# Two gated cross-attention and two mixture-of-experts layers with layer norms

A Trainium2 kernel in raw Bass, and a series of changes to it. Each change is traced through the code, then its result is given.

The kernel runs two cross-attention layers and two expert layers over 512 tokens, held as four tiles of 128 partitions, with one instruction stream per engine. The PE writes every product into the eight-bank PSUM tensor `bank`, ACT and the DVE read the banks back into SBUF, and the Pool engine prepares biases, masks and index rows. In the last layer a shared expert uses the bank pairs in `SHB`, while each of 16 routed experts works on a 128-column window of `gate_ps`, `up_ps` and `down_ps`, which are banks 0-1, 6-7 and 2-3. All order between engines comes from explicit semaphores, and `link` makes an engine wait for its own previous instruction.

## The inputs

The reference program's inputs, by name, type and shape:

~~~text
x: float32 [2, 256, 128]
ctx_1024: float32 [2, 512, 128]
g_xattn: float32 [2]
g_ffn: float32 [2]
L0_xattn_Wq: float32 [128, 128]
L0_xattn_bq: float32 [128]
L0_xattn_Wk: float32 [128, 128]
L0_xattn_bk: float32 [128]
L0_xattn_Wv: float32 [128, 128]
L0_xattn_bv: float32 [128]
L0_xattn_Wo: float32 [128, 128]
L0_xattn_bo: float32 [128]
L0_ffn_gate_w: float32 [8, 128]
L0_ffn_ln_w: float32 [128]
L0_ffn_ln_b: float32 [128]
L0_ffn_fc1s: float32 [8, 512, 128]
L0_ffn_b1s: float32 [8, 512]
L0_ffn_fc2s: float32 [8, 128, 512]
L0_ffn_b2s: float32 [8, 128]
L1_xattn_W_Q: float32 [128, 128]
L1_xattn_b_Q: float32 [128]
L1_xattn_W_K: float32 [128, 128]
L1_xattn_b_K: float32 [128]
L1_xattn_W_V: float32 [128, 128]
L1_xattn_b_V: float32 [128]
L1_xattn_W_O: float32 [128, 128]
L1_xattn_b_O: float32 [128]
L1_ffn_router_w: float32 [16, 128]
L1_ffn_gate_up_proj: float32 [16, 128, 256]
L1_ffn_down_proj: float32 [16, 128, 128]
L1_ffn_shared_gate_w: float32 [512, 128]
L1_ffn_shared_up_w: float32 [512, 128]
L1_ffn_shared_down_w: float32 [128, 512]
~~~

## The kernel

This version passes the check below. Parts that the changes do not touch are left out, as marked.

~~~python
from contextlib import ExitStack
import concourse.bass as bass
from concourse import mybir
P = 128
D = 128
NB = 2
SQ = 256
SK = 512
T = NB * SQ
NT = T // P
KC = SK // P
H = 16
DH = D // H
EPS = 1e-5
SCALE = DH ** -0.5
E0 = 8
CAP0 = T // E0
FF0 = 512
FC0 = FF0 // P
PR0 = E0 * CAP0 // P
HE = 2 * E0
HT = T // 2
MEMBER = 256
E1 = 16
F1 = 128
WIN = 128
LAST = T - WIN
PLACES = T + WIN
WIDE = PLACES + WIN
PC1 = PLACES // P
MORE = T // WIN
SF = 512
SFC = SF // P
TERMS = [(i, j) for i in range(3) for j in range(3)]
NROW = len(TERMS) * DH
GH = 4
ZROW = 64
MROW = 96
KROWS = MROW + 2 * GH
HPE = 8
NG = H // GH
UNITS = NB * NG
C_VEC = 0
V_BQ, V_BK, V_BV, V_LNW, V_LNB, V_BQ1, V_BK1, V_BV1 = range(8)
C_B1 = 8
C_GATE = C_B1 + E0 * FC0
C_ROUT = C_GATE + E0
C_END = C_ROUT + E1
K_ID = 0
K_HE = K_ID + P
K_HS = K_HE + H
K_RANK = K_HS + H
K_WSEL = K_RANK + E1
K_TRI = K_WSEL + PR0 * 3 * E0
K_IOTA = K_TRI + P
K_ONE = K_IOTA + CAP0
K_END = K_ONE + P
LN_ORDER = [0, 1, 4, 2, 3]
def ln_done(k, i):
    return LN_ORDER.index(k) * NT + i + 1
ALU = mybir.AluOpType
ACT = mybir.ActivationFunctionType
AX_X = mybir.AxisListType.X
# ... lines 64 to 67 left out
def build(nc, x, small, consts, selq, onerows, gates, rows, ctxT, w0, w1, fc1T, fc2, b2, shGU, shD, gateup, down, kscr, qscr, out):
    with ExitStack() as ctx:
        def sb(name, shape, dt=F32):
            return ctx.enter_context(nc.sbuf_tensor(name, shape, dt))
        def sem(name):
            return ctx.enter_context(nc.semaphore(name))
        bank = ctx.enter_context(nc.psum_tensor("bank", [P, 8, 512], F32))
        krows = kscr.rearrange("p k s -> (p k) s").rearrange("(j d h) s -> j d h s", j=3, d=DH)
        qrows = nc.dram_tensor("q_rows", (3, DH, H, SQ), BF16).ap()
# ... lines 77 to 91 left out
        def vec(n):
            return small_sb[:, C_VEC + n:C_VEC + n + 1]
        arena = sb("arena", [P, 6 * NT * SK])
        def at(pos, n, pattern, dt=F32, **k):
            v = arena[:, pos:pos + n]
            return (v.bitcast(dt) if dt is not F32 else v).rearrange(pattern, **k)
        def view(n, pattern, **k):
            return at(n * NT * SK, NT * SK, pattern, **k)
# ... lines 100 to 128 left out
        def late_view(at, n, pattern, dt=F32, **k):
            v = late[:, at:at + n]
            return (v.bitcast(dt) if dt is not F32 else v).rearrange(pattern, **k)
# ... lines 132 to 214 left out
        L = {n: sem("load_" + n) for n in ("x", "small", "const", "const_b", "gates", "rows", "ctx", "selq", "selq_up", "w0", "w0_b", "ctx_b", "w1", "fc1", "fc2",
                                           "b2", "sh", "gu", "down")}
        S = {n: sem(n) for n in (
# ... lines 218 to 231 left out
        LN_MV = sem("ln_meanvar")
        LN_RS = sem("ln_rstd")
        RES = sem("residual")
        LN_N = sem("ln_normed")
        FIRSTB = [6, 2, 3, 4]
        PACKB = [None, None, 2, 3, 4, 5, 2, 3]
        TAILT, TAILO = 7, (6, 7)
        SHB = [2, 4, 0, 6]
        SELB = [2, 2, 3, 3, 4]
        SUMB = 5
        FINB = [2, 3, 6, 7]
        SCB = [6, 7, 0, 1]
        SUMB1 = [6] * (UNITS - 1) + [2]
        ROWB = [6, 7, 4, 5]
        HIDB = [0, 1, 6, 7]
        block = ctx.enter_context(nc.Block())
        @block.sync
        def _(sp):
            sp.dma_start(x_sb[:], x).then_inc(L["x"], 16)
            sp.dma_start(ctxT_sb[:, 0:SK], ctxT[:, 0:SK]).then_inc(L["ctx"], 16)
            sp.dma_start(ctxT_sb[:, SK:], ctxT[:, SK:]).then_inc(L["ctx_b"], 16)
            sp.dma_start(const_sb[:, K_RANK:], consts[:, K_RANK:]).then_inc(L["const_b"], 16)
            sp.dma_start(w1_sb[:], w1).then_inc(L["w1"], 16)
            sp.dma_start(selq_bf[:], selq).then_inc(L["selq"], 16)
            for half in range(2):
                sp.dma_start(selq_up[half * HPE * DH:(half + 1) * HPE * DH, :, :, :],
# ... lines 258 to 294 left out
        def _(pool):
            pool.dma_start(small_sb[:], small).then_inc(L["small"], 16)
            pool.dma_start(gates_sb[:], gates).then_inc(L["gates"], 16)
            pool.dma_start(rows_sb[:], rows).then_inc(L["rows"], 16)
            pool.dma_start(b2_sb[:], b2).then_inc(L["b2"], 16)
            gc = [0]
            def link(ins):
                gc[0] += 1
                ins.then_inc(S["gchain"], 1)
                pool.wait_ge(S["gchain"], gc[0])
            link(pool.memset(minus_half[:], -0.5))
            def ln_rstd(k, i):
                pool.wait_ge(LN_MV, ln_done(k, i + 1))
                pool.tensor_scalar(rstd[:, k, i:i + 2].unsqueeze(2), meanvar[:, k, i:i + 2, 1:2], EPS, None, ALU.add)\
                    .then_inc(S["gchain"], 1)
                gc[0] += 1
                pool.wait_ge(S["gchain"], gc[0])
                pool.tensor_tensor(rstd[:, k, i:i + 2], rstd[:, k, i:i + 2], minus_half[:, i:i + 2], ALU.pow)\
                    .then_inc(LN_RS, 2)
            def residual_bias(l, src):
                pool.wait_ge(S["tanh_done"], 1)
                pool.wait_ge(S["bias_sb"], l + 1)
                link(pool.tensor_scalar(gbias[:, l, :], bias[:, l, :], tanhg[:, l:l + 1], None, ALU.mult))
                if l:
                    pool.wait_ge(RES, (1 + 1) * NT)
                for i in range(NT):
                    pool.tensor_tensor(xb_sb[:, i, :], src[:, i, :], gbias[:, l, :], ALU.add).then_inc(S["xb"], 1)
            for i in (0, 2):
                ln_rstd(0, i)
# ... lines 324 to 327 left out
            link(pool.tensor_scalar(member[:], ident, float(-MEMBER), None, ALU.mult))
            pool.tensor_tensor(tri_member[:], member[:], const_sb[:, K_TRI:K_TRI + P], ALU.add).then_inc(S["consts_bf"], 1)
            pool.tensor_scalar(iota_bf[:], const_sb[:, K_IOTA:K_IOTA + CAP0], float(-MEMBER - 1), None, ALU.add)\
                .then_inc(S["consts_bf"], 1)
# ... lines 332 to 345 left out
            link(pool.tensor_scalar(minus_mean[:].unsqueeze(2), meanvar[:, 4, :, 0:1], -1.0, None, ALU.mult))
            pool.tensor_tensor(minus_mean[:], minus_mean[:], rstd[:, 4, :], ALU.mult).then_inc(S["yn_shift"], 1)
            pool.wait_ge(S["score_sb"], 1)
            pool.wait_ge(S["k1_hi"], NB)
# ... lines 350 to 365 left out
            for i in range(NT):
                if i == 0:
                    link(pool.tensor_scalar(xg[:], normed[1][:], tanhg[:, 2:3], None, ALU.mult))
                pool.tensor_tensor(xg[:, i, :], xg[:, i, :], res[0][:, i, :], ALU.add).then_inc(S["xg_sb"], 1)
            pool.wait_ge(S["kept_sb"], 1)
            pool.wait_ge(L["b2"], 16)
# ... lines 372 to 389 left out
            pool.iota(iota_places, [[1, PLACES]], base=0, channel_multiplier=0,
                      allow_small_or_imprecise_dtypes=True).then_inc(S["iota_places_set"], 1)
            pool.memset(zT[:, PLACES:WIDE], 0.0).then_inc(S["iota_places_set"], 1)
            pool.wait_ge(S["sigma_sb"], 1)
            for i in range(NT):
# ... lines 395 to 401 left out
        def _(pe):
            def mm(o, lhsT, rhs, start=True, stop=True, **k):
                return pe.matmul(o, lhsT, rhs, start=start, stop=stop, **k)
            def transpose(o, src, n=P):
                return pe.transpose(o, src, ident[0:n, 0:n])
            def keep_running(n, at_bank, at=0):
                for _ in range(n):
                    mm(bank[:, at_bank, at:T], zeros_bf, selq_bf[:].rearrange("p k h r -> p (k h r)")[:, at:T])
            def normed0_turned(i):
                pe.wait_ge(LN_N, 0 * NT + i + 1)
                transpose(bank[:, 4 + i // 2 * 2, i % 2 * P:(i % 2 + 1) * P], normed[0][:, i, :]).then_inc(S["nT0_ps"], 1)
            def keys0(b):
                mm(bank[:, b, :], w0_sb[:, 1, :], ctxT_sb[:, b * SK:(b + 1) * SK]).then_inc(S["k0_ps"], 1)
            def queries0(half):
                pe.wait_ge(S["nT0_sb"], 2 * half + 2)
                mm(bank[:, 2 + half, 0:SQ], w0_sb[:, 0, :], normedT[0][:, 2 * half:2 * half + 2, :].rearrange("p i t -> p (i t)"))\
                    .then_inc(S["q0_ps"], 2)
            def scores0(i):
                pe.wait_ge(S["k0_sb"], i // 2 + 1)
                pe.wait_ge(S["q0_sb"], i + 1)
                mm(bank[:, 4 + i, :], q0T[:, i, :], k0[:, i // 2, :]).then_inc(S["sc0_ps"], 1)
            def values0(b):
                for c in range(b * KC, (b + 1) * KC):
                    mm(bank[:, 2 + b, (c % KC) * P:(c % KC + 1) * P], ctxT_sb[:, c * P:(c + 1) * P],
                       w0_sb[:, 2, :]).then_inc(S["v0_ps"], 1)
            def probs0_turned(i):
                pe.wait_ge(S["probs0_sb"], i + 1)
                if i == 0:
                    pe.wait_ge(S["bias_sb"], 1)
                if i >= 2:
                    pe.wait_ge(S["v0_sb"], i - 1)
                for c in range(KC):
                    ins = transpose(bank[:, i, c * P:(c + 1) * P], probs0[:, i, c * P:(c + 1) * P])
                ins.then_inc(S["p0T_ps"], 1)
            def weighted0(i):
                pe.wait_ge(S["p0T_sb"], i + 1)
                pe.wait_ge(S["va0_sb"], KC * (i // 2 + 1))
                for c in range(KC):
                    ins = mm(bank[:, 4 + i, 0:H * (DH + 1)], probs0T[:, i, c * P:(c + 1) * P],
                             va0[:, (i // 2) * KC + c, :, :], start=c == 0, stop=c == KC - 1)
                ins.then_inc(S["pv0_ps"], 1)
            def attention0_turned(i):
                pe.wait_ge(S["att0"], i + 1)
                transpose(bank[:, i, 0:P], att[0][:, i, :, :]).then_inc(S["attT0_ps"], 1)
            def project0(i):
                pe.wait_ge(S["attT0_sb"], i + 1)
                mm(bank[:, 4 + i, 0:D], attT[0][:, i, :], w0_sb[:, 3, :]).then_inc(S["o0_ps"], 1)
            pe.wait_ge(S["quiet_set"], 1)
            for _ in range(11):
# ... lines 451 to 457 left out
            pe.wait_ge(L["ctx_b"], 16)
            keys0(1)
            queries0(0)
            normed0_turned(2)
            normed0_turned(3)
            scores0(0)
            queries0(1)
            scores0(1)
            scores0(2)
            pe.wait_ge(L["w0_b"], 16)
            values0(0)
            scores0(3)
            pe.wait_ge(S["bvcol_set"], 2)
            pe.wait_ge(L["rows"], 16)
            pe.wait_ge(L["const_b"], 16)
            mm(bank[:, 0, 0:D], bvcol[:, 0, :], w0_sb[:, 3, :], stop=False)
            mm(bank[:, 0, 0:D], const_sb[0:1, K_ONE:K_ONE + P], rows_sb[0:1, 0, :], start=False).then_inc(S["bias_ps"], 1)
            probs0_turned(0)
            values0(1)
            probs0_turned(1)
            weighted0(0)
            probs0_turned(2)
            weighted0(1)
            attention0_turned(0)
            probs0_turned(3)
            weighted0(2)
            project0(0)
            attention0_turned(1)
            weighted0(3)
            project0(1)
            attention0_turned(2)
            project0(2)
# ... lines 490 to 510 left out
            mm(bank[:, 6, 0:D], bvcol[:, 1, :], w1_sb[:, 3, :], stop=False)
            mm(bank[:, 6, 0:D], const_sb[0:1, K_ONE:K_ONE + P], rows_sb[0:1, 1, :], start=False).then_inc(S["bias_ps"], 1)
            pe.wait_ge(L["selq"], 16)
            keep_running(16, 7)
            pe.wait_ge(S["bias_sb"], 2)
            pe.wait_ge(S["edge_sb"], 1)
            transpose(bank[:, 6, 0:HE], edge[:].to_broadcast([HE, P]), HE).then_inc(S["edge_ps"], 1)
            keep_running(1, 7)
            mm(bank[:, 7, 0:T], zeros_bf, selq_bf[:].rearrange("p k h r -> p (k h r)")[:, 0:T], stop=False)
            def all_before(o, mask, k, n):
                mm(o.rearrange("p (i e) -> p i e", e=E0), ones_bf[:], mask[:, k, :].unsqueeze(1).to_broadcast([P, n, E0]),
                   start=False, stop=False)
# ... lines 523 to 533 left out
            def count_before(pb, mask, n):
                for i in range(NT):
                    o = bank[:, pb, i * n:(i + 1) * n]
                    for k in range(i):
                        mm(o, ones_bf[:], mask[:, k, :], start=k == 0, stop=False)
                    ins = mm(o, tri_bf[:], mask[:, i, :], start=i == 0)
                return ins
# ... lines 541 to 564 left out
            def hidden_rows(c):
                if c == 3:
                    pe.wait_ge(S["kept_sb"], 1)
                for u in range(2):
                    e = 2 * c + u
                    ins = mm(bank[u * CAP0:(u + 1) * CAP0, ROWB[c], :], yT[:, e * CAP0:(e + 1) * CAP0], fc1T_sb[:, e, :])
                ins.then_inc(S["fc1_ps"], 1)
            def hidden_turned(c):
                pe.wait_ge(S["fc1_sb"], c + 1)
                if c < 2:
                    pe.wait_ge(S["sel0T_sb"], c + 1)
                for f in range(FC0):
                    ins = transpose(bank[:, HIDB[c], f * P:(f + 1) * P], hid_rows[:, c, f * P:(f + 1) * P])
                ins.then_inc(S["hid_ps"], 1)
            def expert_out(c):
                pe.wait_ge(S["hidg_sb"], c + 1)
                if c < 2:
                    pe.wait_ge(S["sel0T_sb"], c + 3)
                for f in range(FC0):
                    for u in range(2):
                        ins = mm(bank[u * CAP0:(u + 1) * CAP0, 2 + c, 0:D], hidg[:, c, u, f, :],
                                 fc2_sb[:, 2 * c + u, f, :], start=f == 0, stop=f == FC0 - 1)
                ins.then_inc(S["fc2_ps"], 1)
# ... lines 588 to 601 left out
            for i in range(NT):
# ... lines 603 to 605 left out
                ins.then_inc(S["sc_ps"], 1)
            def normed2_turned(i, at_bank, col):
                pe.wait_ge(LN_N, 2 * NT + i + 1)
                return transpose(bank[:, at_bank, col:col + P], normed[2][:, i, :])
# ... lines 610 to 620 left out
            def next_ring():
# ... lines 622 to 630 left out
                return RING_BANK[n]
            def pack_part(h, part, at_bank, col):
                pick = selq_bf if h < HPE else selq_up
                return mm(bank[0:NROW, at_bank, col:col + SQ], pick[:, part, h % HPE, :], q3[:, part, 0:SQ],
                          start=part == 0, stop=part == 2)
# ... lines 636 to 646 left out
            def raw_scores(u, j, qt):
                b, g = divmod(u, NG)
                h = g * GH + j
                r = next_ring()
                mm(bank[:, r, :], qpack[0:NROW, b, h, qt * P:(qt + 1) * P], kpack[0:NROW, h, b * SK:(b + 1) * SK])\
                    .then_inc(S["ring_full"], 1)
            def max_rows(u):
                r = next_ring()
                pe.wait_ge(S["minus_max_set"], u + 1)
                for qt in range(2):
                    ins = mm(bank[MROW:KROWS, r, qt * P:(qt + 1) * P],
                             minus_max[:, u % 2, qt, :, :].rearrange("p k j -> p (k j)"), ident_bf[:])
                ins.then_inc(S["mrow_ps"], 1)
# ... lines 660 to 689 left out
            def out_rows(u):
                pe.wait_ge(S["outT1_sb"], u + 1)
                r = next_ring()
                for qt in range(2):
                    ins = transpose(bank[:, r, qt * P:(qt + 1) * P], outT1[:, u % 2, qt * P:(qt + 1) * P])
                ins.then_inc(S["ring_full"], 1)
# ... lines 696 to 753 left out
            def shared_gate_up(f, k, tokens):
                return mm(bank[:, SHB[f] + k, tokens], shGU_sb[:, k, f * P:(f + 1) * P],
                          normedT[3][:].rearrange("p i t -> p (i t)")[:, tokens])
# ... lines 757 to 760 left out
                    shared_gate_up(f, k, slice(0, SQ))
            keep_running(6, 1, SQ)
            for i in (2, 3):
                pe.wait_ge(LN_N, 3 * NT + i + 1)
                transpose(bank[:, TAILT, (i - 2) * P:(i - 1) * P], normed[3][:, i, :]).then_inc(S["nT3_ps"], 1)
            for i in range(NT):
                pe.wait_ge(S["nT3_sb"], i + 1)
                mm(bank[:, 6, i * E1:(i + 1) * E1], normedT[3][:, i, :], small_sb[:, C_ROUT:C_ROUT + E1])\
                    .then_inc(S["lg1_ps"], 1)
            pe.wait_ge(L["sh"], 32)
            def shared_in(f):
                for k in range(2):
                    ins = shared_gate_up(f, k, slice(SQ if f < 3 else 0, T))
                ins.then_inc(S["shg_ps"], 1)
            gate_ps, up_ps, down_ps = (bank[:, b:b + 2, :].rearrange("p b n -> p (b n)") for b in (0, 6, 2))
            def no_window(at_bank):
                for w, n in ((0, T), (1, WIDE - T)):
                    mm(bank[:, at_bank + w, 0:n], zeros_bf, selq_bf[:].rearrange("p k h r -> p (k h r)")[:, 0:n])
            def gate_up(e, at):
                for k, o in ((0, gate_ps), (1, up_ps)):
                    ins = mm(o[:, bass.ds(at, WIN)], gateup_sb[:, e, k * F1:(k + 1) * F1], zT[:, bass.ds(at, WIN)])
                return ins
            def project(e, at):
                return mm(down_ps[:, bass.ds(at, WIN)], down_sb[:, e, :], hid1[:, bass.ds(at, WIN)])
            def shared_down(i):
                for f in range(SFC):
                    ins = mm(bank[:, SUMB, i * P:(i + 1) * P], shh[:, f, i * P:(i + 1) * P], shD_sb[:, f, :],
                             start=f == 0, stop=f == SFC - 1)
                return ins
            def routed(over):
                def general(one):
                    for e in range(E1):
                        for k in range(MORE):
                            n = e * MORE + k
                            one(e, pe.value_load(general_int[0:1, n:n + 1], min_val=0, max_val=PLACES))
                def sel1_turned(i, chunks):
                    for c in chunks:
                        ins = pe.transpose(bank[:, SELB[c], :].bitcast(BF16)[:, (c % 2) * T + i * P:(c % 2) * T + (i + 1) * P],
                                           sel1[:, i, c * P:(c + 1) * P], ident_bf[:])
                    return ins
                def gathered(at_bank, col, tokens, part):
                    for i in range(NT):
                        ins = mm(bank[:, at_bank, col:col + tokens.stop - tokens.start], zn3[:, part, i, :], sel1[:, i, tokens],
                                 start=i == 0 and part == 0, stop=i == NT - 1 and part == 2)
                    return ins
                pe.wait_ge(S["shh_sb"], 1)
                for i in range(NT):
                    pe.wait_ge(S["sel1_sb"], i + 1)
                    ins = sel1_turned(i, range(PC1 - 1))
                ins.then_inc(S["sel1T_ps"], 1)
                pe.wait_ge(S["shh_sb"], 2)
                pe.wait_ge(S["zn_p"], 1)
                gathered(5, 0, slice(0, T), 0)
                for i in range(NT):
                    ins = sel1_turned(i, (PC1 - 1,))
                ins.then_inc(S["sel1T_ps"], 1)
                pe.wait_ge(S["zn_p"], 2)
                gathered(5, 0, slice(0, T), 1)
                pe.wait_ge(S["zn_p3"], 1)
                gathered(5, 0, slice(0, T), 2).then_inc(S["zT_ps"], 1)
                pe.wait_ge(S["shh_sb"], 3)
                no_window(0)
                pe.wait_ge(S["sel1T_sb"], PC1)
                for part in range(3):
                    ins = gathered(4, T // 2, slice(T, PLACES), part)
                ins.then_inc(S["zT_ps"], 1)
                pe.wait_ge(S["shh_sb"], SFC)
                no_window(6)
                pe.wait_ge(L["gu"], 32)
                pe.wait_ge(S["zT_sb"], 2)
                pe.wait_ge(S["iota_places_set"], 2)
                for e in range(E1 - 1):
                    gate_up(e, first[e])
                if over:
                    pe.wait_ge(S["general_set"], 1)
                    general(gate_up)
                gate_up(E1 - 1, first[E1 - 1]).then_inc(S["gu_ps"], 1)
                no_window(2)
                shared_down(0)
                shared_down(1)
                pe.wait_ge(L["down"], 16)
                pe.wait_ge(S["hid1_sb"], 1)
                for e in range(E1 - 1):
                    project(e, first[e])
                if over:
                    general(project)
                project(E1 - 1, first[E1 - 1]).then_inc(S["down_ps"], 1)
                shared_down(2)
                pe.wait_ge(S["moe1T_sb"], 1)
                for c in range(PC1):
                    ins = transpose(bank[:, c // KC, (c % KC) * P:(c % KC + 1) * P], moe1T[:, c * P:(c + 1) * P])
                ins.then_inc(S["moe1_ps"], 1)
                shared_down(3).then_inc(S["shd_ps"], 1)
                pe.wait_ge(S["moe1_sb"], 1)
                for i in range(NT):
                    for c in range(PC1):
# ... lines 857 to 881 left out
        def _(act):
            act.dma_start(const_sb[:, 0:K_RANK], consts[:, 0:K_RANK]).then_inc(L["const"], 16)
            act.dma_start(w0_sb[:, 0:2, :], w0[:, 0:2, :]).then_inc(L["w0"], 16)
            act.dma_start(w0_sb[:, 2:4, :], w0[:, 2:4, :]).then_inc(L["w0_b"], 16)
            act.wait_ge(S["quiet_set"], 1)
            act.activation(tanhg[:, 0:1], quiet[:, 0:1], ACT.Tanh)
            def copies(ps, sbs, dst, src):
                for i in range(NT):
                    act.wait_ge(S[ps], i + 1)
                    act.copy(dst(i), src(i)).then_inc(S[sbs], 1)
            act.wait_ge(L["small"], 16)
            for half in range(2):
# ... lines 894 to 897 left out
                act.activation(q0T[:, 2 * half:2 * half + 2, :].rearrange("p i t -> p (i t)"), bank[:, 2 + half, 0:SQ],
                               ACT.Identity, bias=vec(V_BQ)).then_inc(S["q0_sb"], 2)
            act.wait_ge(L["gates"], 16)
            act.activation(tanhg[:], gates_sb[:], ACT.Tanh).then_inc(S["tanh_done"], 1)
            def probabilities(i):
                act.wait_ge(S["shift0"], i + 1)
                act.activation(probs0[:, i, :], shifted[:, i, :], ACT.Exp, scale=SCALE).then_inc(S["probs0_sb"], 1)
            def probs0_copied(i):
                act.wait_ge(S["p0T_ps"], i + 1)
                act.copy(probs0T[:, i, :], bank[:, i, :]).then_inc(S["p0T_sb"], 1)
            def attention0_copied(i):
                act.wait_ge(S["attT0_ps"], i + 1)
                act.copy(attT[0][:, i, :], bank[:, i, 0:P]).then_inc(S["attT0_sb"], 1)
            def values0_copied(b):
                act.wait_ge(S["v0_ps"], (b + 1) * KC)
                act.copy(v0[:, b, :], bank[:, 2 + b, :]).then_inc(S["v0_sb"], 1)
            probabilities(0)
            probabilities(1)
            values0_copied(0)
            act.wait_ge(S["bias_ps"], 1)
            act.copy(bias[:, 0, :], bank[:, 0, 0:D]).then_inc(S["bias_sb"], 1)
            probabilities(2)
            probs0_copied(0)
            values0_copied(1)
            probabilities(3)
            probs0_copied(1)
            probs0_copied(2)
            attention0_copied(0)
            probs0_copied(3)
            for i in range(1, NT):
                attention0_copied(i)
            for b in range(NB):
                act.wait_ge(S["k1_ps"], b + 1)
                act.activation(k1[:, b * SK:(b + 1) * SK], bank[:, b, :], ACT.Identity, bias=vec(V_BK1))\
                    .then_inc(S["k1_sb"], 1)
            copies("nT1_ps", "nT1_sb", lambda i: normedT[1][:, i, :], lambda i: bank[:, 2 + i, 0:P])
# ... lines 934 to 939 left out
            act.wait_ge(L["const_b"], 16)
            act.copy(tri_bf[:], const_sb[:, K_TRI:K_TRI + P]).then_inc(S["consts_bf"], 1)
            act.copy(ones_bf[:], const_sb[:, K_ONE:K_ONE + P]).then_inc(S["consts_bf"], 1)
            act.copy(ident_bf[:], ident).then_inc(S["consts_bf"], 1)
            act.wait_ge(S["yn_shift"], 1)
# ... lines 945 to 956 left out
            for c in range(NB * KC):
                act.wait_ge(S["v1_ps"], KC * (c // KC + 1))
                act.copy(va1[:, c, :, 0:DH], bank[:, 2 + c // KC, (c % KC) * P:(c % KC + 1) * P]
                         .rearrange("p (h d) -> p h d", d=DH)).then_inc(S["va1_sb"], 1)
            act.wait_ge(S["bias_ps"], 2)
            act.copy(bias[:, 1, :], bank[:, 6, 0:D]).then_inc(S["bias_sb"], 1)
            act.wait_ge(S["sel0T_ps"], NT)
            for c in range(PR0):
# ... lines 965 to 976 left out
            def pack_head(h):
                act.wait_ge(S["qp_ps"], h + 1)
                act.copy(qpack[0:NROW, 0, h, :], bank[0:NROW, FIRSTB[h], 0:SQ]).then_inc(S["qpack_sb"], 1)
            def pack(pair):
                act.wait_ge(S["qp_ps"], 2 * pair + 2)
                act.copy(qpack[0:NROW, 0, 2 * pair:2 * pair + 2, :],
                         bank[0:NROW, PACKB[pair], :].rearrange("p (h t) -> p h t", h=2)).then_inc(S["qpack_sb"], 2)
# ... lines 984 to 988 left out
            for s in range(UNITS + 5):
                for j in range(GH):
# ... lines 991 to 1013 left out
                    if (s, j) == (0, 1):
                        act.wait_ge(S["q1_ps"], NT)
                        act.activation(q1[:, SQ:], bank[:, 5, 0:SQ], ACT.Identity, bias=vec(V_BQ1)).then_inc(S["q1_sb"], 2)
                    if 2 + s * GH + j < H // 2:
                        pack(2 + s * GH + j)
# ... lines 1019 to 1032 left out
            def shared_gate(f):
                act.wait_ge(S["shg_ps"], f + 1)
                act.activation(sgate[:, f, :], bank[:, SHB[f], :], ACT.Silu).then_inc(S["shg_sb"], 1)
            def sel1_copied(c):
                act.copy(sel1T[:, c, :], bank[:, SELB[c], :].bitcast(BF16)[:, (c % 2) * T:(c % 2 + 1) * T])\
                    .then_inc(S["sel1T_sb"], 1)
            shared_gate(0)
            shared_gate(1)
# ... lines 1041 to 1065 left out
        def _(dve):
            chain = [0]
            def link(ins):
                chain[0] += 1
                ins.then_inc(S["vchain"], 1)
                dve.wait_ge(S["vchain"], chain[0])
            def ln_stats(k, i, src):
                link(dve.bn_stats(stats[:, k, i, :], src))
                dve.bn_aggr(meanvar[:, k, i, :], stats[:, k, i, :]).then_inc(LN_MV, 1)
            def ln_apply(k, i):
                dve.wait_ge(LN_RS, ln_done(k, i))
                dve.tensor_scalar(normed[k][:, i, :], ln_in[k][:, i, :], meanvar[:, k, i, 0:1], rstd[:, k, i:i + 1],
                                  ALU.subtract, ALU.mult).then_inc(LN_N, 1)
            dve.memset(quiet[:], 0.0).then_inc(S["quiet_set"], 1)
            link(dve.memset(top[:], 0.0))
# ... lines 1081 to 1085 left out
            def masked_keys(b):
                dve.wait_ge(S["k0_ps"], b + 1)
                dve.scalar_tensor_tensor(
                    out=k0[:, b, :].rearrange("p (j h) -> p j h", h=H),
                    in0=bank[:, b, :].rearrange("p (j h) -> p j h", h=H), scalar=vec(V_BK),
                    in1=he.unsqueeze(1).to_broadcast([P, SK // H, H]), op0=ALU.add, op1=ALU.mult)\
                    .then_inc(S["k0_sb"], 1)
# ... lines 1093 to 1095 left out
            for l, v in ((0, V_BV), (1, V_BV1)):
                dve.tensor_copy(bvcol[:, l, :], vec(v).to_broadcast([P, P])).then_inc(S["bvcol_set"], 1)
            dve.wait_ge(L["const"], 16)
            masked_keys(0)
# ... lines 1100 to 1109 left out
            def attention0(i):
                dve.wait_ge(S["pv0_ps"], i + 1)
                pv = bank[:, 4 + i, 0:H * (DH + 1)].rearrange("p (h d) -> p h d", d=DH + 1)
                link(dve.reciprocal(rden0[:, i, :].unsqueeze(2), pv[:, :, DH:DH + 1]))
                dve.tensor_tensor(att[0][:, i, :, :], pv[:, :, 0:DH],
                                  rden0[:, i, :].unsqueeze(2).to_broadcast([P, H, DH]), ALU.mult).then_inc(S["att0"], 1)
            def residual0(i):
                dve.wait_ge(S["o0_ps"], i + 1)
                dve.wait_ge(S["xb"], i + 1)
                dve.scalar_tensor_tensor(out=res[0][:, i, :], in0=bank[:, 4 + i, 0:D], scalar=tanhg[:, 0:1],
                                         in1=xb_sb[:, i, :], op0=ALU.mult, op1=ALU.add).then_inc(RES, 1)
                dve.wait_ge(RES, 0 * NT + i + 1)
                ln_stats(1, i, res[0][:, i, :])
# ... lines 1123 to 1128 left out
            def stats_again(i):
                dve.wait_ge(LN_N, 1 * NT + i + 1)
                ln_stats(4, i, normed[1][:, i, :])
# ... lines 1132 to 1145 left out
            dve.tensor_tensor(score[:].rearrange("p (a h) e -> p h a e", h=2), ex[:].rearrange("p (h a) e -> p h a e", h=2),
                              sme[:].rearrange("p (h a) -> p h a", h=2).unsqueeze(3).to_broadcast([P, 2, NT // 2, E0]),
                              ALU.mult).then_inc(S["score_sb"], 1)
            dve.wait_ge(S["scT_ps"], 1)
            src = bank[0:HE, 5, 0:HT]
# ... lines 1151 to 1156 left out
            link(dve.tensor_tensor(pairmax[:], top[0:HE, :], other[0:HE, ::-1], ALU.max))
            dve.tensor_reduce(edge[:], pairmax[:], AX_X, ALU.min).then_inc(S["edge_sb"], 1)
            dve.wait_ge(S["edge_ps"], 1)
            by_half = score[:].rearrange("p (a h) e -> p h a e", h=2)
# ... lines 1161 to 1173 left out
            dve.wait_ge(S["yT_ps"], 1)
            dve.tensor_scalar(yT[:], bank[:, 4, :], vec(V_LNW), vec(V_LNB), ALU.mult, ALU.add).then_inc(S["yT_sb"], 1)
            dve.wait_ge(S["kept_ps"], 1)
            dve.wait_ge(L["const_b"], 16)
            link(dve.tensor_tensor(keptp[:], bank[:, 5, 0:PR0 * 3 * E0].rearrange("p (c k) -> p c k", k=3 * E0),
                                   const_sb[:, K_WSEL:K_WSEL + PR0 * 3 * E0].rearrange("p (c k) -> p c k", k=3 * E0),
                                   ALU.mult))
            dve.tensor_reduce(kept[:], keptp[:], AX_X, ALU.add).then_inc(S["kept_sb"], 1)
            dve.wait_ge(S["k3_sb"], 1)
            def rows_out(c):
                dve.wait_ge(S["fc1_ps"], c + 1)
                dve.tensor_copy(hid_rows[:, c, :], bank[:, ROWB[c], :]).then_inc(S["fc1_sb"], 1)
            def hidden(c):
                dve.wait_ge(S["hid_ps"], c + 1)
                dve.tensor_tensor(
                    hid[:, c, :, :, :].rearrange("p u f s -> p f u s"),
                    bank[:, HIDB[c], :].rearrange("p (f u s) -> p f u s", f=FC0, u=2),
                    small_sb[:, C_B1 + 2 * FC0 * c:C_B1 + 2 * FC0 * (c + 1)].rearrange("p (u f) -> p f u", u=2).unsqueeze(3)
                    .to_broadcast([P, FC0, 2, CAP0]), ALU.add).then_inc(S["hid_sb"], 1)
            rows_out(0)
            rows_out(1)
# ... lines 1195 to 1200 left out
            for c in range(PR0):
                dve.wait_ge(S["fc2_ps"], c + 1)
                dve.wait_ge(S["b2w_sb"], c + 1)
                dve.scalar_tensor_tensor(out=moe0[:, c, :], in0=bank[:, 2 + c, 0:D], scalar=kept[:, c:c + 1],
                                         in1=b2w[:, c, :], op0=ALU.mult, op1=ALU.add).then_inc(S["moe0_sb"], 1)
            for i in range(NT):
                dve.wait_ge(S["sc_ps"], i + 1)
                dve.wait_ge(S["xg_sb"], i + 1)
                dve.scalar_tensor_tensor(out=res[1][:, i, :], in0=bank[:, SCB[i], 0:D], scalar=tanhg[:, 2:3],
                                         in1=xg[:, i, :], op0=ALU.mult, op1=ALU.add).then_inc(RES, 1)
                dve.wait_ge(RES, 1 * NT + i + 1)
                ln_stats(2, i, res[1][:, i, :])
# ... lines 1213 to 1218 left out
            dve.wait_ge(S["q1_ps"], 2)
            dve.tensor_scalar(by_tile(q3[:, 0, t]), q_ps, vec(V_BQ1), None, ALU.add).then_inc(S["q3_sb"], 1)
            dve.wait_ge(S["q3_sb"], 1)
            dve.scalar_tensor_tensor(out=by_tile(q1r[:, t]), in0=q_ps, scalar=vec(V_BQ1), in1=by_tile(q3[:, 0, t]),
                                     op0=ALU.add, op1=ALU.subtract).then_inc(S["q1_sb"], 2)
            dve.wait_ge(S["q1_sb"], 2)
            dve.tensor_copy(q3[:, 1, t], q1r[:, t]).then_inc(S["q3_sb"], 1)
# ... lines 1226 to 1229 left out
            def residual3(i):
                dve.wait_ge(S["o1_ps"], max(i + 1, 2))
                dve.wait_ge(S["xb"], NT + i + 1)
                o = bank[:, 1, (2 + i) * P:(3 + i) * P] if i < 2 else bank[:, TAILO[i - 2], 0:D]
                dve.scalar_tensor_tensor(out=res[2][:, i, :], in0=o, scalar=tanhg[:, 1:2],
                                         in1=xb_sb[:, i, :], op0=ALU.mult, op1=ALU.add).then_inc(RES, 1)
                dve.wait_ge(RES, 2 * NT + i + 1)
                ln_stats(3, i, res[2][:, i, :])
            high_at = {}
            def unit_max(u):
                b, g = divmod(u, NG)
                return mx1[:, b * 2:b * 2 + 2, g * GH:(g + 1) * GH]
            def max_high(u):
                dve.wait_ge(S["ring_free"], MAXED[u])
                if u >= 2:
                    dve.wait_ge(S["mrow_ps"], u - 1)
                dve.tensor_scalar(minus_max[:, u % 2, :, 0, :], unit_max(u), -1.0, None, ALU.mult).then_inc(S["vchain"], 1)
                chain[0] += 1
                high_at[u] = chain[0]
            def max_low(u):
                dve.wait_ge(S["vchain"], high_at[u])
                dve.scalar_tensor_tensor(out=minus_max[:, u % 2, :, 1, :], in0=unit_max(u), scalar=-1.0,
                                         in1=minus_max[:, u % 2, :, 0, :], op0=ALU.mult, op1=ALU.subtract)\
                    .then_inc(S["minus_max_set"], 1)
# ... lines 1254 to 1289 left out
            rank = const_sb[:, K_RANK:K_RANK + E1].unsqueeze(1).to_broadcast([P, NT, E1])
            dve.tensor_reduce(mx16[:], lg1, AX_X, ALU.max).then_inc(S["mx16_sb"], 1)
            dve.wait_ge(S["mx16_sb"], 1)
            link(dve.tensor_tensor(eq16[:], lg1, mx16[:].unsqueeze(2).to_broadcast([P, NT, E1]), ALU.is_equal))
# ... lines 1294 to 1297 left out
            dve.wait_ge(S["sig_e"], 1)
            link(dve.tensor_scalar(sig[:, 1, :], sig[:, 0, :], 1.0, None, ALU.add))
            dve.reciprocal(sig[:, 2, :], sig[:, 1, :]).then_inc(S["sigma_sb"], 1)
            def shared_hidden(f):
                dve.wait_ge(S["shg_sb"], f + 1)
                dve.tensor_tensor(shh[:, f, :], bank[:, SHB[f] + 1, :], sgate[:, f, :], ALU.mult)\
                    .then_inc(S["shh_sb"], 1)
            dve.wait_ge(S["count_ps"], 1)
            link(dve.tensor_copy(count[:], bank[:, 7, NT * E1:(NT + 1) * E1]))
            link(dve.tensor_tensor_scan(upto[:], const_sb[:, K_ONE:K_ONE + E1], count[:], 0.0, ALU.mult, ALU.add))
            link(dve.tensor_tensor(start[:], upto[:], count[:], ALU.subtract))
            link(dve.tensor_scalar(start_moved[:], start[:], float(LAST), float(WIN), ALU.is_gt, ALU.mult))
            link(dve.tensor_tensor(start[:], start[:], start_moved[:], ALU.add))
            link(dve.tensor_tensor(placed[:], bank[:, 7, 0:NT * E1].rearrange("p (i e) -> p i e", e=E1),
                                   start[:].unsqueeze(1).to_broadcast([P, NT, E1]), ALU.add))
            link(dve.tensor_tensor(placed[:], placed[:], oh[:], ALU.mult))
            link(dve.tensor_reduce(place[:], placed[:], AX_X, ALU.add))
            link(dve.tensor_reduce(most[:], count[0:1, :], AX_X, ALU.max))
            link(dve.tensor_copy(starts_int[:, 0:1], most[:]))
            dve.tensor_copy(starts_int[:, 1:1 + E1], start[0:1, :]).then_inc(S["starts_set"], 1)
            dve.wait_ge(S["iota_places_set"], 1)
            for i in range(NT):
                dve.tensor_scalar(sel1[:, i, :], iota_places, place[:, i:i + 1], None, ALU.is_equal)\
                    .then_inc(S["sel1_sb"], 1)
            for f in range(SFC):
                shared_hidden(f)
            link(dve.tensor_tensor(last_start[:], start[:], count[:], ALU.add))
            link(dve.tensor_scalar(last_start[:], last_start[:], float(-WIN), None, ALU.add))
            for k in range(MORE):
                link(dve.scalar_tensor_tensor(out=clipped[:], in0=start[0:1, :], scalar=float(k * WIN),
                                              in1=last_start[0:1, :], op0=ALU.add, op1=ALU.min))
                set_k = dve.tensor_tensor(general_int[0:1, k:E1 * MORE:MORE], clipped[:], start[0:1, :], ALU.max)
                if k == MORE - 1:
                    set_k.then_inc(S["general_set"], 1)
                else:
                    link(set_k)
            dve.wait_ge(S["gate1_sb"], 1)
            dve.tensor_tensor(hid1, bank[:, 6:8, :].rearrange("p b n -> p (b n)")[:, 0:WIDE], gate1, ALU.mult)\
                .then_inc(S["hid1_sb"], 1)
            dve.wait_ge(S["shd_ps"], 1)
            for i in range(NT):
                dve.scalar_tensor_tensor(out=xs[:, i, :], in0=bank[:, SUMB, i * P:(i + 1) * P], scalar=tanhg[:, 3:4],
                                         in1=res[2][:, i, :], op0=ALU.mult, op1=ALU.add).then_inc(S["xs_sb"], 1)
            for i in range(NT):
                dve.wait_ge(S["final_ps"], i + 1)
                dve.wait_ge(S["xs_sb"], i + 1)
                dve.scalar_tensor_tensor(out=res[3][:, i, :], in0=bank[:, FINB[i], 0:D], scalar=tanhg[:, 3:4],
                                         in1=xs[:, i, :], op0=ALU.mult, op1=ALU.add).then_inc(S["res3"], 1)
SCORE_LAG = 2 * GH - 1
VALUE_LAG = 3 * GH - 1
OUT_SLOT = 1
def max_slot(s):
    return 1 if s < UNITS else 0
def ring_items():
    items = []
    for s in range(UNITS + 5):
        for j in range(GH):
            if s < UNITS:
                items += [("score", s, j, 0), ("score", s, j, 1)]
            if j == max_slot(s) and 0 <= s - 1 < UNITS:
                items.append(("max", s - 1))
            if j == OUT_SLOT and 0 <= s - 4 < UNITS:
                items.append(("out", s - 4))
    return items
RING = ring_items()
RING_BANK = [(7, 0, 1)[n % 3] for n in range(len(RING))]
LAST_SCORE = RING.index(("score", UNITS - 1, GH - 1, 1))
SPARE_FROM = max(n for n in range(LAST_SCORE + 1) if RING_BANK[n] == 1)
RING_BANK[LAST_SCORE + 1:] = [(7, 0)[n % 2] for n in range(len(RING) - LAST_SCORE - 1)]
FIRST_ATT, FIRST_OUT, FIRST_NORM = (UNITS, 1), (UNITS, 3), (UNITS + 1, 3)
READ = [sum(it[0] != "max" for it in RING[:n + 1]) for n in range(len(RING))]
MAXED = [READ[RING.index(("score", u, GH - 1, 1))] for u in range(UNITS)]
OUT_ITEM = [READ[RING.index(("out", u))] for u in range(UNITS)]
def kernel(**a):
# ... lines 1372 to 1388 left out
    consts = np.concatenate(
        [np.eye(P, dtype=f32), (p[:, None] // DH == heads).astype(f32), (p[:, None] % H == heads).astype(f32),
         np.tile(np.arange(E1, 0, -1, dtype=f32), (P, 1)), wsel.reshape(P, -1),
         (p[:, None] < p[None, :]).astype(f32), np.tile(np.arange(1, CAP0 + 1, dtype=f32), (P, 1)),
# ... lines 1393 to 1399 left out
    arrays = {
        "x": tiles, "small": small, "consts": consts, "selq": selq, "onerows": np.ones((2, H, NB * SK), mybir.dt.np(BF16)),
        "gates": np.tile(np.concatenate([a["g_xattn"], a["g_ffn"]]), (P, 1)),
# ... lines 1403 to 1416 left out
    for name, v in arrays.items():
        feed[f"in_{name}"] = np.ascontiguousarray(v)
        aps[name] = nc.dram_tensor(f"in_{name}", v.shape, mybir.dt.from_np(v.dtype), kind="ExternalInput").ap()
    kscr = nc.dram_tensor("k_parts", (P, 3, NB * SK), BF16).ap()
    qscr = nc.dram_tensor("q_parts", ((H - HPE) * DH, 3, T), BF16).ap()
    out = nc.dram_tensor("out", (P, NT, D), F32, kind="ExternalOutput").ap()
# ... lines 1423 to 1427 left out
~~~

## The check

Each version is built for the chip and then run in the instruction-level simulator with its race detector on. The run must end, and the outputs must be finite and agree with the reference within bounds. A version can fail by a data race (a PSUM bank conflict among them), a semaphore race, a deadlock, NaN or inf, wrong values, a read of memory that it has not written, or a refusal by the build. The simulator fills memory that was never written with NaN and refuses most reads of bytes that still belong to an earlier tile.

## Change 1, to the kernel above

~~~diff
--- before.py
+++ after.py
@@ -818,8 +818,6 @@
                 gathered(5, 0, slice(0, T), 1)
                 pe.wait_ge(S["zn_p3"], 1)
                 gathered(5, 0, slice(0, T), 2).then_inc(S["zT_ps"], 1)
-                pe.wait_ge(S["shh_sb"], 3)
-                no_window(0)
                 pe.wait_ge(S["sel1T_sb"], PC1)
                 for part in range(3):
                     ins = gathered(4, T // 2, slice(T, PLACES), part)
~~~

The PE no longer waits for `shh_sb` to reach 3 and no longer zeroes banks 0 and 1 with `no_window(0)` before the `gate_up` matmuls. Two things are to be checked: whether the columns of `gate_ps` that no window writes hold finite values that add nothing to `hid1`, and whether every read of banks 0 and 1 by the shared expert ends before `gate_up` writes them.

`WIDE` is 768, so the columns concerned are all of bank 0 and columns 0 to 255 of bank 1. `SHB[2]` is 0: the shared expert's third gate and up products were written there, and they are finite. `no_window(6)` still writes zeros over 512 columns of bank 6 and 256 of bank 7, and `hid1` is that `up_ps` times `gate1`, so a column without a window gives zero. Such a column also goes no further: `project` reads `hid1[:, bass.ds(at, WIN)]` at the same offsets at which `gate_up` wrote. The first place holds.

Each `shared_hidden(f)` adds 1 to `shh_sb`, and the PE passes `pe.wait_ge(S["shh_sb"], SFC)`, 4, before any `gate_up`. The fourth addition comes from `shared_hidden(3)`, which waits for `shg_sb` 4, so all four Silu reads on ACT have ended, bank 0's included. `shared_hidden(2)`, the reader of bank 1, is among the four counted. `gathered(4, ...)`, which can now come sooner, writes bank 4 only, which the earlier wait for `shh_sb` 2 has freed of the shared expert.

Verdict: it passes the check.

Result: the version passed the check.

## Change 2, on top of change 1

~~~diff
--- before.py
+++ after.py
@@ -426,7 +426,7 @@
                        w0_sb[:, 2, :]).then_inc(S["v0_ps"], 1)
             def probs0_turned(i):
                 pe.wait_ge(S["probs0_sb"], i + 1)
-                if i == 0:
+                if i == 1:
                     pe.wait_ge(S["bias_sb"], 1)
                 if i >= 2:
                     pe.wait_ge(S["v0_sb"], i - 1)
@@ -470,8 +470,8 @@
             pe.wait_ge(S["bvcol_set"], 2)
             pe.wait_ge(L["rows"], 16)
             pe.wait_ge(L["const_b"], 16)
-            mm(bank[:, 0, 0:D], bvcol[:, 0, :], w0_sb[:, 3, :], stop=False)
-            mm(bank[:, 0, 0:D], const_sb[0:1, K_ONE:K_ONE + P], rows_sb[0:1, 0, :], start=False).then_inc(S["bias_ps"], 1)
+            mm(bank[:, 1, 0:D], bvcol[:, 0, :], w0_sb[:, 3, :], stop=False)
+            mm(bank[:, 1, 0:D], const_sb[0:1, K_ONE:K_ONE + P], rows_sb[0:1, 0, :], start=False).then_inc(S["bias_ps"], 1)
             probs0_turned(0)
             values0(1)
             probs0_turned(1)
@@ -822,8 +822,7 @@
                 for part in range(3):
                     ins = gathered(4, T // 2, slice(T, PLACES), part)
                 ins.then_inc(S["zT_ps"], 1)
-                pe.wait_ge(S["shh_sb"], SFC)
-                no_window(6)
+                pe.wait_ge(S["shh_sb"], SFC + 2)
                 pe.wait_ge(L["gu"], 32)
                 pe.wait_ge(S["zT_sb"], 2)
                 pe.wait_ge(S["iota_places_set"], 2)
@@ -833,9 +832,9 @@
                     pe.wait_ge(S["general_set"], 1)
                     general(gate_up)
                 gate_up(E1 - 1, first[E1 - 1]).then_inc(S["gu_ps"], 1)
-                no_window(2)
                 shared_down(0)
                 shared_down(1)
+                pe.wait_ge(S["shh_sb"], SFC + 3)
                 pe.wait_ge(L["down"], 16)
                 pe.wait_ge(S["hid1_sb"], 1)
                 for e in range(E1 - 1):
@@ -913,7 +912,7 @@
             probabilities(1)
             values0_copied(0)
             act.wait_ge(S["bias_ps"], 1)
-            act.copy(bias[:, 0, :], bank[:, 0, 0:D]).then_inc(S["bias_sb"], 1)
+            act.copy(bias[:, 0, :], bank[:, 1, 0:D]).then_inc(S["bias_sb"], 1)
             probabilities(2)
             probs0_copied(0)
             values0_copied(1)
@@ -1308,17 +1307,27 @@
             link(dve.tensor_tensor(start[:], start[:], start_moved[:], ALU.add))
             link(dve.tensor_tensor(placed[:], bank[:, 7, 0:NT * E1].rearrange("p (i e) -> p i e", e=E1),
                                    start[:].unsqueeze(1).to_broadcast([P, NT, E1]), ALU.add))
-            link(dve.tensor_tensor(placed[:], placed[:], oh[:], ALU.mult))
-            link(dve.tensor_reduce(place[:], placed[:], AX_X, ALU.add))
             link(dve.tensor_reduce(most[:], count[0:1, :], AX_X, ALU.max))
             link(dve.tensor_copy(starts_int[:, 0:1], most[:]))
             dve.tensor_copy(starts_int[:, 1:1 + E1], start[0:1, :]).then_inc(S["starts_set"], 1)
+            link(dve.tensor_tensor(placed[:], placed[:], oh[:], ALU.mult))
+            link(dve.tensor_reduce(place[:], placed[:], AX_X, ALU.add))
             dve.wait_ge(S["iota_places_set"], 1)
             for i in range(NT):
                 dve.tensor_scalar(sel1[:, i, :], iota_places, place[:, i:i + 1], None, ALU.is_equal)\
                     .then_inc(S["sel1_sb"], 1)
-            for f in range(SFC):
+            def no_window(at_bank):
+                dve.memset(bank[:, at_bank:at_bank + 2, :].rearrange("p b n -> p (b n)")[:, 0:WIDE], 0.0)\
+                    .then_inc(S["shh_sb"], 1)
+            for f in range(3):
                 shared_hidden(f)
+            dve.wait_ge(S["shh_sb"], 3)
+            no_window(0)
+            shared_hidden(3)
+            dve.wait_ge(S["shh_sb"], 5)
+            no_window(6)
+            dve.wait_ge(S["sel1T_sb"], PC1)
+            no_window(2)
             link(dve.tensor_tensor(last_start[:], start[:], count[:], ALU.add))
             link(dve.tensor_scalar(last_start[:], last_start[:], float(-WIN), None, ALU.add))
             for k in range(MORE):
~~~

The first bias sum moves to bank 1, window zeroing moves from PE matmuls to DVE memsets counted on `shh_sb`, and `starts_int` is written before `place`. Two things are to be checked: whether each `shh_sb` threshold orders the memsets against all other uses of their banks, and whether bank 1 is free from the bias matmuls until the copy into `bias` has read it.

On the DVE, three `shared_hidden` calls bring `shh_sb` to 3, `no_window(0)` to 4, `shared_hidden(3)` to 5, `no_window(6)` to 6 and `no_window(2)` to 7. The wait for 3 puts the memset of banks 0 and 1 behind `shared_hidden(2)`, which itself waited for ACT's Silu through `shg_sb`; the wait for 5 does so for banks 6 and 7. Banks 2 and 3 hold `sel1` chunks 0 to 3, and the DVE waits for `sel1T_sb` `PC1`, 5, all the copies, before `no_window(2)`. The PE starts `gate_up` at 6 and `project` at 7, and has passed `sel1T_sb` 5 by then, so no circle forms. Counts 1 and 2 keep their meaning, and the `placed` read of bank 7 still precedes `starts_set`.

Bank 1 last held `keys0(1)`. `scores0(2)` waits for `k0_sb` 2, so that product has been read before the bias matmuls. After them the PE writes bank 0 in `probs0_turned(0)` and bank 3 in `values0(1)`. The next writer of bank 1, `probs0_turned(1)`, waits for `bias_sb` 1, which the copy adds.

Verdict: it passes the check.

Result: the version passed the check.

## Change 3, on top of change 1

~~~diff
--- before.py
+++ after.py
@@ -822,8 +822,7 @@
                 for part in range(3):
                     ins = gathered(4, T // 2, slice(T, PLACES), part)
                 ins.then_inc(S["zT_ps"], 1)
-                pe.wait_ge(S["shh_sb"], SFC)
-                no_window(6)
+                pe.wait_ge(S["shh_sb"], SFC + 2)
                 pe.wait_ge(L["gu"], 32)
                 pe.wait_ge(S["zT_sb"], 2)
                 pe.wait_ge(S["iota_places_set"], 2)
@@ -833,9 +832,9 @@
                     pe.wait_ge(S["general_set"], 1)
                     general(gate_up)
                 gate_up(E1 - 1, first[E1 - 1]).then_inc(S["gu_ps"], 1)
-                no_window(2)
                 shared_down(0)
                 shared_down(1)
+                pe.wait_ge(S["shh_sb"], SFC + 3)
                 pe.wait_ge(L["down"], 16)
                 pe.wait_ge(S["hid1_sb"], 1)
                 for e in range(E1 - 1):
@@ -913,7 +912,7 @@
             probabilities(1)
             values0_copied(0)
             act.wait_ge(S["bias_ps"], 1)
-            act.copy(bias[:, 0, :], bank[:, 0, 0:D]).then_inc(S["bias_sb"], 1)
+            act.copy(bias[:, 0, :], bank[:, 1, 0:D]).then_inc(S["bias_sb"], 1)
             probabilities(2)
             probs0_copied(0)
             values0_copied(1)
@@ -1308,8 +1307,6 @@
             link(dve.tensor_tensor(start[:], start[:], start_moved[:], ALU.add))
             link(dve.tensor_tensor(placed[:], bank[:, 7, 0:NT * E1].rearrange("p (i e) -> p i e", e=E1),
                                    start[:].unsqueeze(1).to_broadcast([P, NT, E1]), ALU.add))
-            link(dve.tensor_tensor(placed[:], placed[:], oh[:], ALU.mult))
-            link(dve.tensor_reduce(place[:], placed[:], AX_X, ALU.add))
             link(dve.tensor_reduce(most[:], count[0:1, :], AX_X, ALU.max))
             link(dve.tensor_copy(starts_int[:, 0:1], most[:]))
             dve.tensor_copy(starts_int[:, 1:1 + E1], start[0:1, :]).then_inc(S["starts_set"], 1)
~~~

The PE's remaining `no_window` calls give way to waits on higher `shh_sb` counts, ACT copies the first bias from bank 1, and the DVE steps that mask `placed` and reduce it into `place` go. Two things are to be checked: whether the DVE's increments bring `shh_sb` to `SFC + 2` and `SFC + 3`, and whether bank 1 holds the bias sum when `bias` is copied.

The printed increments of `shh_sb` come from `shared_hidden(f)`, one for each of `SFC` = 4 rounds, and the diff adds none on the DVE. The count ends at 4, so the PE's wait for `SFC + 2`, 6, could never pass. The bias matmuls still write `bank[:, 0, 0:D]`, while ACT now copies bank 1, where `keys0(1)` left its product: `bias` receives finite, wrong numbers.

Neither fault is what stops the run first. `place` has lost its writer, `link(dve.tensor_reduce(place[:], placed[:], AX_X, ALU.add))`. After `iota_places_set` the DVE goes on to `sel1[:, i, :]`, whose scalar operand is `place[:, i:i + 1]`, and at `i` = 0 it reads SBUF bytes that were not written.

The PE needs `sel1_sb` 1 to 4 from exactly these instructions before it comes to its wait for 6, so the stall lies later. The wrong bias would show only in the outputs.

Verdict: it reads memory that it has not written, or goes out of bounds.

Result: the version read memory that it had not written, or went out of bounds.

~~~text
RuntimeError: Attempt to read data for sbuf tensor place (id: 85) accessed memory that's uninitialized
~~~

## Change 4, on top of change 2

~~~diff
--- before.py
+++ after.py
@@ -426,7 +426,7 @@
                        w0_sb[:, 2, :]).then_inc(S["v0_ps"], 1)
             def probs0_turned(i):
                 pe.wait_ge(S["probs0_sb"], i + 1)
-                if i == 1:
+                if i == 0:
                     pe.wait_ge(S["bias_sb"], 1)
                 if i >= 2:
                     pe.wait_ge(S["v0_sb"], i - 1)
@@ -773,9 +773,6 @@
                     ins = shared_gate_up(f, k, slice(SQ if f < 3 else 0, T))
                 ins.then_inc(S["shg_ps"], 1)
             gate_ps, up_ps, down_ps = (bank[:, b:b + 2, :].rearrange("p b n -> p (b n)") for b in (0, 6, 2))
-            def no_window(at_bank):
-                for w, n in ((0, T), (1, WIDE - T)):
-                    mm(bank[:, at_bank + w, 0:n], zeros_bf, selq_bf[:].rearrange("p k h r -> p (k h r)")[:, 0:n])
             def gate_up(e, at):
                 for k, o in ((0, gate_ps), (1, up_ps)):
                     ins = mm(o[:, bass.ds(at, WIN)], gateup_sb[:, e, k * F1:(k + 1) * F1], zT[:, bass.ds(at, WIN)])
~~~

The wait on `bias_sb` in `probs0_turned` moves from the second tile to the first, and the PE's definition of `no_window` is deleted. Two things are to be checked: whether `bias_sb` can reach 1 without `probs0_turned(0)` and always does so before bank 1 is overwritten, and whether no PE code calls the deleted `no_window`.

ACT adds the first `bias_sb` with its copy of `bank[:, 1, 0:D]`. In front of that copy stand `probabilities(0)`, `probabilities(1)`, `values0_copied(0)` with its wait for `v0_ps` 4, and the wait for `bias_ps` 1. The PE issues all four `scores0`, the four matmuls of `values0(0)` and both bias matmuls ahead of `probs0_turned(0)`. ACT's first wait on `p0T_ps`, in `probs0_copied(0)`, follows the copy. So the count reaches 1 while the PE stands at the moved wait.

The next writer of bank 1 is `probs0_turned(1)`. It follows `probs0_turned(0)` in the PE's program, so a wait at `i == 0` holds it back too; between the two only `values0(1)` writes, into bank 3.

In the version it starts from, the printed PE code has a wait for `shh_sb` at `SFC + 2` before `gate_up` and at `SFC + 3` before `project`, and no call of `no_window`. The calls with 0, 6 and 2 stand in the DVE function, which defines its own `no_window` with `dve.memset`.

Verdict: it passes the check.

Result: the version passed the check.
